# The setup phase's on-chip step tables: a separate buffer for the per-step block count

A Trainium2 kernel in raw Bass, reviewed for correctness before it was run.

## The reference

~~~python
import numpy as np
import jax
import jax.numpy as jnp
def _softmax(x, axis=-1):
    return jax.nn.softmax(x, axis=axis)
def _gelu(x):
    return jax.nn.gelu(x, approximate=True)
def _silu(x):
    return jax.nn.silu(x)
def _sigmoid(x):
    return jax.nn.sigmoid(x)
def _layernorm(x, axis=-1, eps=1e-05):
    m = jnp.mean(x, axis=axis, keepdims=True)
    v = jnp.var(x, axis=axis, keepdims=True)
    return (x - m) / jnp.sqrt(v + eps)
def _scatter_add(tgt, idx, src, axis=0):
    return tgt.at[idx].add(src)
def _segment_sum(src, seg, n):
    return jax.ops.segment_sum(src, seg, n)
kernel_name = 'mk_gnn_resnorm_d2_gnn_r16_f9fbe6'
def setup_inputs(seed: int=0):
    np.random.seed(seed)
    _w = jnp.asarray
    def _rec_inputs():
        import jax
        import jax.numpy as jnp
        _gk = jax.random.key(seed)
        x = -0.0002117 + 1 * jax.random.normal(jax.random.fold_in(_gk, 1), (6250, 256), jnp.float32)
        src = jax.random.randint(jax.random.fold_in(_gk, 2), (100000,), 0, 6250, jnp.int32)
        dst = jnp.minimum((6250 * jax.random.uniform(jax.random.fold_in(_gk, 3), (100000,)) ** 2.0).astype(jnp.int32), 99999)
        _o = jnp.argsort(dst, stable=True)
        src = src[_o]
        dst = dst[_o]
        edge_attr_194 = 0.000189139 + 1.00015 * jax.random.normal(jax.random.fold_in(_gk, 12), (100000, 194), jnp.float32)
        edge_weight = jax.random.uniform(jax.random.fold_in(_gk, 14), (100000,), jnp.float32, 0.0, 0.03125)
        return (x, src, dst, edge_attr_194, edge_weight)
    x, src, dst, edge_attr_194, edge_weight = _rec_inputs()
    def _L0_gnn_setup():
        import jax, jax.numpy as jnp
        import numpy as np
        N_NODES = 6250
        N_EDGES = 200000
        DIM = 256
        LEAKY_SLOPE = 0.2
        EPS = 1e-12
        key = jax.random.key(seed)
        ks = jax.random.split(key, 8)
        embeddings = jax.random.normal(ks[0], (N_NODES, DIM), dtype=jnp.float32)
        edge_src = jax.random.randint(ks[1], (N_EDGES,), 0, N_NODES, dtype=jnp.int32)
        edge_dst = jax.random.randint(ks[2], (N_EDGES,), 0, N_NODES, dtype=jnp.int32)
        edge_val = jax.random.uniform(ks[3], (N_EDGES,), dtype=jnp.float32) / 32.0
        scale = 1.0 / np.sqrt(DIM)
        W1 = jax.random.normal(ks[4], (DIM, DIM), dtype=jnp.float32) * scale
        b1 = jax.random.normal(ks[5], (DIM,), dtype=jnp.float32) * 0.01
        W2 = jax.random.normal(ks[6], (DIM, DIM), dtype=jnp.float32) * scale
        b2 = jax.random.normal(ks[7], (DIM,), dtype=jnp.float32) * 0.01
        return {'embeddings': embeddings, 'edge_src': edge_src, 'edge_dst': edge_dst, 'edge_val': edge_val, 'W1': W1, 'b1': b1, 'W2': W2, 'b2': b2}
    _L0_gnn_all = _L0_gnn_setup()
    _L0_gnn_in = {k: v for k, v in _L0_gnn_all.items() if k in ('W1', 'b1', 'W2', 'b2')}
    del _L0_gnn_all
    def _L1_gnn_setup():
        import jax, jax.numpy as jnp
        import numpy as np
        N = 3125
        E = 15625
        IN = 256
        OUT = 256
        H = 4
        C = OUT // H
        MSG = 128
        TIME = 64
        ED = MSG + TIME + 2
        def _glorot(k, shape):
            return (jax.random.normal(k, shape, jnp.float32) / np.sqrt(shape[0])).astype(jnp.float32)
        def _tconv(x, src, dst, edge_attr, Wq, bq, Wk, bk, Wv, bv, We, Ws, bs):
            n = x.shape[0]
            q = (x @ Wq + bq).reshape(n, H, C)
            k = (x @ Wk + bk).reshape(n, H, C)
            v = (x @ Wv + bv).reshape(n, H, C)
            e = (edge_attr @ We).reshape(-1, H, C)
            kj = k[src] + e
            vj = v[src] + e
            logits = jnp.einsum('ehc,ehc->eh', q[dst], kj) / np.sqrt(C)
            m = jax.lax.stop_gradient(jax.ops.segment_max(logits, dst, num_segments=n))
            ex = jnp.exp(logits - m[dst])
            denom = jax.ops.segment_sum(ex, dst, num_segments=n)
            a = ex / (denom[dst] + 1e-16)
            agg = jax.ops.segment_sum(vj * a[:, :, None], dst, num_segments=n)
            return agg.reshape(n, H * C) + x @ Ws + bs
        ks = jax.random.split(jax.random.key(seed), 16)
        z = lambda: jnp.zeros((H * C,), jnp.float32)
        inp = {'x': jax.random.normal(ks[0], (N, IN), jnp.float32), 'edge_index': jax.random.randint(ks[1], (2, E), 0, N), 'edge_attr': jax.random.normal(ks[2], (E, ED), jnp.float32), 'Wq1': _glorot(ks[3], (IN, H * C)), 'bq1': z(), 'Wk1': _glorot(ks[4], (IN, H * C)), 'bk1': z(), 'Wv1': _glorot(ks[5], (IN, H * C)), 'bv1': z(), 'We1': _glorot(ks[6], (ED, H * C)), 'Ws1': _glorot(ks[7], (IN, H * C)), 'bs1': z(), 'Wq2': _glorot(ks[8], (OUT, H * C)), 'bq2': z(), 'Wk2': _glorot(ks[9], (OUT, H * C)), 'bk2': z(), 'Wv2': _glorot(ks[10], (OUT, H * C)), 'bv2': z(), 'We2': _glorot(ks[11], (ED, H * C)), 'Ws2': _glorot(ks[12], (OUT, H * C)), 'bs2': z()}
        return inp
    _L1_gnn_all = _L1_gnn_setup()
    _L1_gnn_in = {k: v for k, v in _L1_gnn_all.items() if k in ('Wq1', 'bq1', 'Wk1', 'bk1', 'Wv1', 'bv1', 'We1', 'Ws1', 'bs1', 'Wq2', 'bq2', 'Wk2', 'bk2', 'Wv2', 'bv2', 'We2', 'Ws2', 'bs2')}
    del _L1_gnn_all
    return {'x': x, 'src': src, 'dst': dst, 'edge_attr_194': edge_attr_194, 'edge_weight': edge_weight, 'L0_gnn_W1': _L0_gnn_in['W1'], 'L0_gnn_b1': _L0_gnn_in['b1'], 'L0_gnn_W2': _L0_gnn_in['W2'], 'L0_gnn_b2': _L0_gnn_in['b2'], 'L1_gnn_Wq1': _L1_gnn_in['Wq1'], 'L1_gnn_bq1': _L1_gnn_in['bq1'], 'L1_gnn_Wk1': _L1_gnn_in['Wk1'], 'L1_gnn_bk1': _L1_gnn_in['bk1'], 'L1_gnn_Wv1': _L1_gnn_in['Wv1'], 'L1_gnn_bv1': _L1_gnn_in['bv1'], 'L1_gnn_We1': _L1_gnn_in['We1'], 'L1_gnn_Ws1': _L1_gnn_in['Ws1'], 'L1_gnn_bs1': _L1_gnn_in['bs1'], 'L1_gnn_Wq2': _L1_gnn_in['Wq2'], 'L1_gnn_bq2': _L1_gnn_in['bq2'], 'L1_gnn_Wk2': _L1_gnn_in['Wk2'], 'L1_gnn_bk2': _L1_gnn_in['bk2'], 'L1_gnn_Wv2': _L1_gnn_in['Wv2'], 'L1_gnn_bv2': _L1_gnn_in['bv2'], 'L1_gnn_We2': _L1_gnn_in['We2'], 'L1_gnn_Ws2': _L1_gnn_in['Ws2'], 'L1_gnn_bs2': _L1_gnn_in['bs2']}
def reference(x, src, dst, edge_attr_194, edge_weight, L0_gnn_W1, L0_gnn_b1, L0_gnn_W2, L0_gnn_b2, L1_gnn_Wq1, L1_gnn_bq1, L1_gnn_Wk1, L1_gnn_bk1, L1_gnn_Wv1, L1_gnn_bv1, L1_gnn_We1, L1_gnn_Ws1, L1_gnn_bs1, L1_gnn_Wq2, L1_gnn_bq2, L1_gnn_Wk2, L1_gnn_bk2, L1_gnn_Wv2, L1_gnn_bv2, L1_gnn_We2, L1_gnn_Ws2, L1_gnn_bs2):
    import jax
    import jax.numpy as jnp
    def _L0_gnn_ref(embeddings, edge_src, edge_dst, edge_val, W1, b1, W2, b2):
        import jax, jax.numpy as jnp
        import numpy as np
        N_NODES = 6250
        N_EDGES = 200000
        DIM = 256
        LEAKY_SLOPE = 0.2
        EPS = 1e-12
        ego_emb = embeddings @ W1.T + b1
        messages = edge_val[:, None] * embeddings[edge_src]
        neighbor_emb = jax.ops.segment_sum(messages, edge_dst, num_segments=embeddings.shape[0])
        interaction_emb = neighbor_emb * embeddings
        side_emb = (neighbor_emb + interaction_emb) @ W2.T + b2
        out = ego_emb + side_emb
        out = jnp.where(out >= 0, out, LEAKY_SLOPE * out)
        norm = jnp.sqrt(jnp.sum(out * out, axis=1, keepdims=True))
        return out / jnp.maximum(norm, EPS)
    def _L1_gnn_ref(x, edge_index, edge_attr, Wq1, bq1, Wk1, bk1, Wv1, bv1, We1, Ws1, bs1, Wq2, bq2, Wk2, bk2, Wv2, bv2, We2, Ws2, bs2):
        import jax, jax.numpy as jnp
        import numpy as np
        N = 3125
        E = 15625
        IN = 256
        OUT = 256
        H = 4
        C = OUT // H
        MSG = 128
        TIME = 64
        ED = MSG + TIME + 2
        def _glorot(k, shape):
            return (jax.random.normal(k, shape, jnp.float32) / np.sqrt(shape[0])).astype(jnp.float32)
        def _tconv(x, src, dst, edge_attr, Wq, bq, Wk, bk, Wv, bv, We, Ws, bs):
            n = x.shape[0]
            q = (x @ Wq + bq).reshape(n, H, C)
            k = (x @ Wk + bk).reshape(n, H, C)
            v = (x @ Wv + bv).reshape(n, H, C)
            e = (edge_attr @ We).reshape(-1, H, C)
            kj = k[src] + e
            vj = v[src] + e
            logits = jnp.einsum('ehc,ehc->eh', q[dst], kj) / np.sqrt(C)
            m = jax.lax.stop_gradient(jax.ops.segment_max(logits, dst, num_segments=n))
            ex = jnp.exp(logits - m[dst])
            denom = jax.ops.segment_sum(ex, dst, num_segments=n)
            a = ex / (denom[dst] + 1e-16)
            agg = jax.ops.segment_sum(vj * a[:, :, None], dst, num_segments=n)
            return agg.reshape(n, H * C) + x @ Ws + bs
        src, dst = (edge_index[0], edge_index[1])
        h = jax.nn.relu(_tconv(x, src, dst, edge_attr, Wq1, bq1, Wk1, bk1, Wv1, bv1, We1, Ws1, bs1))
        return _tconv(h, src, dst, edge_attr, Wq2, bq2, Wk2, bk2, Wv2, bv2, We2, Ws2, bs2)
    edge_index = jnp.stack([src, dst])
    x = _layernorm(x + _L0_gnn_ref(x, src, dst, edge_weight, L0_gnn_W1, L0_gnn_b1, L0_gnn_W2, L0_gnn_b2), axis=-1)
    x = _layernorm(x + _L1_gnn_ref(x, edge_index, edge_attr_194, L1_gnn_Wq1, L1_gnn_bq1, L1_gnn_Wk1, L1_gnn_bk1, L1_gnn_Wv1, L1_gnn_bv1, L1_gnn_We1, L1_gnn_Ws1, L1_gnn_bs1, L1_gnn_Wq2, L1_gnn_bq2, L1_gnn_Wk2, L1_gnn_bk2, L1_gnn_Wv2, L1_gnn_bv2, L1_gnn_We2, L1_gnn_Ws2, L1_gnn_bs2), axis=-1)
    return x
_drawn_inputs = setup_inputs
def setup_inputs(seed=0):
    import zlib
    import numpy as np
    out = dict(_drawn_inputs(seed))
    spreads = {'L1_gnn_bq1': (0.0, 0.1),
     'L1_gnn_bk1': (0.0, 2.0),
     'L1_gnn_bv1': (0.0, 0.1),
     'L1_gnn_bs1': (0.0, 0.1),
     'L1_gnn_bq2': (0.0, 0.1),
     'L1_gnn_bk2': (0.0, 2.0),
     'L1_gnn_bv2': (0.0, 0.1),
     'L1_gnn_bs2': (0.0, 0.1)}
    factors = {'edge_weight': 8.0,
     'L0_gnn_b1': 64.0,
     'L0_gnn_W2': 8.0,
     'L0_gnn_b2': 64.0,
     'L0_gnn_W1': 4.484}
    for name, (base, spread) in spreads.items():
        noise = np.random.default_rng([zlib.crc32(name.encode()), seed]).standard_normal(out[name].shape)
        drawn = base * np.exp(spread * noise) if base else spread * noise
        out[name] = jnp.asarray(drawn.astype(out[name].dtype))
    for name, factor in factors.items():
        out[name] = (out[name] * factor).astype(out[name].dtype)
    return out
~~~

## The kernel before

This version failed with a data race:

~~~text
RaceCondition: Single-core race (core 0)
WRITE(setup_moved) without proper synchronization with prior op READ(setup_moved) which is DVE instruction #30, but this WRITE is only synchronized with DVE instructions through #28.
Prior Instruction I-289 : DVE TensorScalarPtr out=[dt.float32@setup_quad_set+21:[[28, 128], [1, 7]]] in=[dt.float32@setup_moved_set:[[7, 128], [1, 7]], 782] op0=AluOpType.min reverse0=False op1=AluOpType.bypass reverse1=False apply_transpose=False is_tensor_scalar_addr=False is_scalar_tensor_tensor=False is_tensor_tensor_scan=False negate_second_output=False  update:S[setup_quad_set]++1
Current Instruction I-290 : DVE TensorReduce out=[dt.float32@setup_moved_set:[[7, 128], [1, 7]]] in=[dt.float32@setup_past_set:[[343, 128], [49, 7], [1, 49]]] op=AluOpType.add axis=AxisListType.X  update:S[setup_reckoned]++1
~~~

Parts that the change does not touch are left out, as marked.

~~~python
from contextlib import ExitStack
import numpy as np
import concourse.bass as bass
from concourse import mybir
P = 128
D = 256
H = 4
C = D // H
KD = D // P
HV = C + 1
VALS = H * HV
BATCH = 16
ROWS = 32
RW = H * ROWS
BIG = float(2.0 ** 100)
LEAKY = 0.2
NORM_EPS = 1e-12
LN_EPS = 1e-5
SUM_EPS = 1e-16
NODE_AHEAD = 5
NOWHERE = 8191
F32 = mybir.dt.float32
BF16 = mybir.dt.bfloat16
I32 = mybir.dt.int32
ALU = mybir.AluOpType
ACT = mybir.ActivationFunctionType
AXIS = mybir.AxisListType
class Shapes:
    def __init__(self, nodes, edges, attrs):
        self.nodes, self.edges, self.attrs = nodes, edges, attrs
        self.blocks = -(-nodes // P)
        self.rows = self.blocks * P
        self.full_tiles = -(-edges // P)
        self.tiles = self.full_tiles + 1
        self.steps = -(-(self.full_tiles + self.blocks) // BATCH) * BATCH
        self.groups = -(-self.steps // P)
        self.table = self.groups * P
        self.batches = self.steps // BATCH
        self.ka = -(-attrs // 32) * 16
        assert nodes <= NOWHERE and self.blocks + 1 <= P
class Phase:
    def __init__(self, nc, name):
        self.nc, self.name, self.stack = nc, name, ExitStack()
        self.signals = []
    def __enter__(self):
        self.stack.__enter__()
        return self
    def sb(self, name, shape, dtype=F32):
        return self.stack.enter_context(self.nc.sbuf_tensor(f"{self.name}_{name}", shape, dtype))
    def psum(self, name):
        return self.stack.enter_context(self.nc.psum_tensor(f"{self.name}_{name}", [P, 512], F32))
    def sem(self, name):
        self.signals.append(self.nc.alloc_semaphore(name=f"{self.name}_{name}"))
        return self.signals[-1]
    def sems(self, name, n):
        return [self.sem(f"{name}{i}") for i in range(n)]
    def __exit__(self, *said):
        self.nc.all_engine_barrier()
        self.nc.clear_and_free_semaphores(self.signals)
        self.nc.all_engine_barrier()
        return self.stack.__exit__(*said)
def rows_of(table, index):
    return dict(in_=table, in_offset=bass.IndirectOffsetOnAxis(ap=index, axis=0))
class Numbers:
    def __init__(self, e, name, row, most):
        self.e, self.row, self.most = e, row, most
        self.regs = [e.alloc_register(name=f"{name}{n}") for n in range(4)]
    def at(self, i):
        if i % 4 == 0:
            self.e.load(self.regs, self.row[0:1, i:i + 4])
        return self.e.snap(self.regs[i % 4], min_val=0, max_val=self.most)
def tables(nc, keep, t, s, pens, locals16, singles):
    G, B, S = s.groups, s.blocks, s.table
    B1 = B + 1
    k = {}
    def sb(name, shape, dtype=F32):
        k[name] = keep.enter_context(nc.sbuf_tensor(name, shape, dtype))
        return k[name]
    ident = sb("ident", [P, P])
    iota = sb("iota", [P, P])
    own = sb("own", [P, 1])
    src = sb("src", [P, S], I32)
    local = sb("local", [P, S])
    weight = sb("weight", [P, S])
    tile_row = sb("tile_row", [1, S], I32)
    acc_row = sb("acc_row", [1, S], I32)
    q_row = sb("q_row", [1, S], I32)
    goes_on = sb("goes_on", [1, s.batches])
    acc = sb("acc", [P, B * VALS])
    sb("q", [P, B * D])
    with Phase(nc, "setup") as ph:
        firsts_i = ph.sb("firsts_i", [B1, s.tiles], I32)
        firsts = ph.sb("firsts", [B1, s.tiles])
        below = ph.sb("below", [B1, s.tiles])
        bound = ph.sb("bound", [P, 1])
        step_no = ph.sb("step_no", [P, G])
        col = ph.sb("col", [B1, 4])
        tile_i = ph.sb("tile_i", [B1, 1], I32)
        cut_i = ph.sb("cut_i", [B1, P], I32)
        cut = ph.sb("cut", [B1, P])
        start_wide = ph.sb("start_wide", [B1, P])
        begin = ph.sb("begin", [P, B1])
        part = ph.sb("part", [P, B1], I32)
        low = ph.sb("low", [P, B1])
        high = ph.sb("high", [P, B1])
        count = ph.sb("count", [P, B])
        upto = ph.sb("upto", [P, B])
        shift = ph.sb("shift", [P, B])
        delta = ph.sb("delta", [P, B])
        past = ph.sb("past", [P, G, B])
        past_by = ph.sb("past_by", [P, G, B])
        quad = ph.sb("quad", [P, 4, G])
        moved = ph.sb("moved", [P, G])
        base = ph.sb("base", [P, G])
        tile_of = ph.sb("tile_of", [P, G], I32)
        dst_i = ph.sb("dst_i", [P, G, P], I32)
        src_i = ph.sb("src_i", [P, G, P], I32)
        w = ph.sb("w", [P, G, P])
        dst = ph.sb("dst", [P, G, P])
        src_f = ph.sb("src_f", [P, G, P])
        loc = ph.sb("loc", [P, G, P])
        loc16 = ph.sb("loc16", [P, G, P], BF16)
        pen = ph.sb("pen", [P, G, P - 1])
        quad_rows = ph.sb("quad_rows", [4 * G, P])
        quads = ph.sb("quads", [1, 4, S])
        link = ph.sb("link", [1, S + 1])
        same = ph.sb("same", [1, S])
        link_pen = ph.sb("link_pen", [1, S + 1])
        single = ph.sb("single", [1, 2, S])
        spread, quad_up = ph.psum("spread"), ph.psum("quad_up")
        turned = [ph.psum("turned0"), ph.psum("turned1")]
        quad_table = nc.dram_tensor("quad_table", [4 * G, P], F32, kind="Internal").ap()
        firsts_got, cut_got, rows_got = ph.sem("firsts_got"), ph.sem("cut_got"), ph.sems("rows_got", G)
        ident_made, counted_off, acc_clear = ph.sem("ident_made"), ph.sem("counted_off"), ph.sem("acc_clear")
        tiles_found, starts_made, starts_spread, reckoned = (
            ph.sem(n) for n in ("tiles_found", "starts_made", "starts_spread", "reckoned"))
        floated, located, penned, turn_done, src_taken, others_taken = (
            ph.sem(n) for n in ("floated", "located", "penned", "turn_done", "src_taken", "others_taken"))
        quad_set, quad_turned, quad_down, quad_stored, quads_got = (
            ph.sem(n) for n in ("quad_set", "quad_turned", "quad_down", "quad_stored", "quads_got"))
        linked, stored = ph.sem("linked"), ph.sem("stored")
        with nc.Block() as block:
            @block.sync
            def _(e):
                e.dma_start(firsts_i[:], t["dst_first"].to_broadcast([B1, s.tiles])).then_inc(firsts_got, 16)
                for g in range(G):
                    e.wait_ge(located, 2 * g + 2)
                    e.dma_start(locals16[g * P:(g + 1) * P, :], loc16[:, g, :]).then_inc(stored, 16)
                    e.wait_ge(penned, 2 * g + 2)
                    e.dma_start(pens[g * P:(g + 1) * P, 1:P], pen[:, g, :]).then_inc(stored, 16)
                e.wait_ge(quad_down, 1)
                e.dma_start(quad_table, quad_rows[:]).then_inc(quad_stored, 16)
                e.wait_ge(quad_stored, 16)
                e.dma_start(quads[:].rearrange("p a s -> p (a s)"),
                            quad_table.rearrange("a s -> (a s)").unsqueeze(0)).then_inc(quads_got, 16)
                e.wait_ge(linked, 6)
                e.dma_start(pens[:, 0:1].rearrange("s o -> o s"), link_pen[:, 0:S], allow_slow_non_contiguous=True).then_inc(stored, 16)
                e.dma_start(pens[:, P:P + 1].rearrange("s o -> o s"), link_pen[:, 1:S + 1],
                            allow_slow_non_contiguous=True).then_inc(stored, 16)
                e.wait_ge(linked, 9)
                e.dma_start(singles.unsqueeze(0), single[:]).then_inc(stored, 16)
                e.wait_ge(stored, 16 * (2 * G + 3))
            @block.gpsimd
            def _(e):
                e.iota(bound[:], pattern=[[0, 1]], base=0, channel_multiplier=P,
                       allow_small_or_imprecise_dtypes=True).then_inc(counted_off, 1)
                e.iota(step_no[:], pattern=[[P, G]], base=0, channel_multiplier=1,
                       allow_small_or_imprecise_dtypes=True).then_inc(counted_off, 1)
                e.iota(iota[:], pattern=[[1, P]], base=0, channel_multiplier=0,
                       allow_small_or_imprecise_dtypes=True).then_inc(counted_off, 1)
                e.iota(own[:], pattern=[[0, 1]], base=0, channel_multiplier=1,
                       allow_small_or_imprecise_dtypes=True).then_inc(counted_off, 1)
                e.memset(ident[:], 0.0).then_inc(ident_made, 1)
                e.wait_ge(ident_made, 1)
                e.affine_select(out=ident[:], in_=ident[:], compare_op=ALU.not_equal, fill=1.0, base=0,
                                pattern=[[-1, P]], channel_multiplier=1).then_inc(ident_made, 1)
                e.wait_ge(tiles_found, 5)
                e.indirect_dma_start(out=cut_i[:], out_offset=None,
                                     **rows_of(t["dst_tiles"], tile_i[:, 0:1])).then_inc(cut_got, 16)
                e.wait_ge(reckoned, 20)
                for g in range(G):
                    e.indirect_dma_start(out=dst_i[:, g, :], out_offset=None,
                                         **rows_of(t["dst_tiles"], tile_of[:, g:g + 1])).then_inc(rows_got[g], 16)
                    e.indirect_dma_start(out=src_i[:, g, :], out_offset=None,
                                         **rows_of(t["src_tiles"], tile_of[:, g:g + 1])).then_inc(rows_got[g], 16)
                    e.indirect_dma_start(out=w[:, g, :], out_offset=None,
                                         **rows_of(t["weight_tiles"], tile_of[:, g:g + 1])).then_inc(rows_got[g], 16)
                e.memset(acc[:], 0.0).then_inc(acc_clear, 1)
                e.wait_ge(acc_clear, 1)
            @block.tensor
            def _(e):
                e.wait_ge(ident_made, 2)
                e.wait_ge(starts_made, 4)
                e.matmul(spread[:, 0:B1], start_wide[:], ident[0:B1, 0:B1], start=True, stop=True).then_inc(starts_spread, 1)
                for g in range(G):
                    if g >= 2:
                        e.wait_ge(src_taken, g - 1)
                        e.wait_ge(others_taken, 2 * g - 2)
                    e.wait_ge(rows_got[g], 48)
                    e.wait_ge(floated, 2 * g + 2)
                    e.wait_ge(located, 2 * g + 1)
                    e.transpose(turned[g % 2][:, 0:P], src_f[:, g, :], ident[:])
                    e.transpose(turned[g % 2][:, P:2 * P], loc[:, g, :], ident[:])
                    e.transpose(turned[g % 2][:, 2 * P:3 * P], w[:, g, :], ident[:]).then_inc(turn_done, 1)
                e.wait_ge(quad_set, 2 * G + 2)
                e.transpose(quad_up[0:4 * G, 0:P], quad[:].rearrange("p a g -> p (a g)"), ident[:]).then_inc(quad_turned, 1)
            @block.vector
            def _(e):
                e.wait_ge(firsts_got, 16)
                e.tensor_copy(firsts[:], firsts_i[:]).then_inc(tiles_found, 1)
                e.wait_ge(counted_off, 4)
                e.wait_ge(tiles_found, 1)
                e.tensor_scalar(below[:], firsts[:], bound[0:B1, 0:1], None, ALU.is_lt).then_inc(tiles_found, 1)
                e.wait_ge(tiles_found, 2)
                e.tensor_reduce(col[:, 0:1], below[:], AXIS.X, ALU.add).then_inc(tiles_found, 1)
                e.wait_ge(tiles_found, 3)
                e.tensor_scalar(col[:, 1:2], col[:, 0:1], -1.0, 0.0, ALU.add, ALU.max).then_inc(tiles_found, 1)
                e.wait_ge(tiles_found, 4)
                e.tensor_copy(tile_i[:], col[:, 1:2]).then_inc(tiles_found, 1)
                e.wait_ge(cut_got, 16)
                e.tensor_copy(cut[:], cut_i[:]).then_inc(starts_made, 1)
                e.wait_ge(starts_made, 1)
                e.tensor_scalar(start_wide[:], cut[:], bound[0:B1, 0:1], None, ALU.is_lt).then_inc(starts_made, 1)
                e.wait_ge(starts_made, 2)
                e.tensor_reduce(col[:, 2:3], start_wide[:], AXIS.X, ALU.add).then_inc(starts_made, 1)
                e.wait_ge(starts_made, 3)
                e.scalar_tensor_tensor(start_wide[:], col[:, 1:2].to_broadcast([B1, P]), float(P),
                                       col[:, 2:3].to_broadcast([B1, P]), ALU.mult, ALU.add).then_inc(starts_made, 1)
                e.wait_ge(starts_spread, 1)
                e.tensor_copy(begin[:], spread[:, 0:B1]).then_inc(reckoned, 1)
                e.wait_ge(reckoned, 1)
                e.tensor_copy(part[:], begin[:]).then_inc(reckoned, 1)
                e.wait_ge(reckoned, 2)
                e.tensor_scalar(part[:], part[:], 7, None, ALU.arith_shift_right).then_inc(reckoned, 1)
                e.wait_ge(reckoned, 3)
                e.tensor_copy(low[:], part[:]).then_inc(reckoned, 1)
                e.wait_ge(reckoned, 4)
                e.tensor_scalar(part[:], begin[:], float(P - 1), None, ALU.add).then_inc(reckoned, 1)
                e.wait_ge(reckoned, 5)
                e.tensor_scalar(part[:], part[:], 7, None, ALU.arith_shift_right).then_inc(reckoned, 1)
                e.wait_ge(reckoned, 6)
                e.tensor_copy(high[:], part[:]).then_inc(reckoned, 1)
                e.tensor_tensor(count[:], begin[:, 1:], begin[:, 0:B], ALU.is_gt).then_inc(reckoned, 1)
                e.wait_ge(reckoned, 8)
                e.tensor_tensor(shift[:], high[:, 1:], low[:, 0:B], ALU.subtract).then_inc(reckoned, 1)
                e.wait_ge(reckoned, 9)
                e.tensor_tensor(count[:], count[:], shift[:], ALU.mult).then_inc(reckoned, 1)
                e.wait_ge(reckoned, 10)
                e.tensor_tensor_scan(upto[:], count[:], count[:], 0.0, ALU.add, ALU.bypass).then_inc(reckoned, 1)
                e.wait_ge(reckoned, 11)
                e.tensor_tensor(shift[:], low[:, 0:B], upto[:], ALU.subtract).then_inc(reckoned, 1)
                e.wait_ge(reckoned, 12)
                e.tensor_tensor(shift[:], shift[:], count[:], ALU.add).then_inc(reckoned, 1)
                e.memset(delta[:], float(2 * NOWHERE)).then_inc(reckoned, 1)
                e.wait_ge(reckoned, 14)
                e.tensor_tensor(delta[:, 0:B - 1], shift[:, 1:], shift[:, 0:B - 1], ALU.subtract).then_inc(reckoned, 1)
                e.tensor_tensor(past[:], upto[:].unsqueeze(1).to_broadcast([P, G, B]),
                                step_no[:].unsqueeze(2).to_broadcast([P, G, B]), ALU.is_le).then_inc(reckoned, 1)
                e.wait_ge(reckoned, 16)
                e.tensor_tensor(past_by[:], past[:], delta[:].unsqueeze(1).to_broadcast([P, G, B]), ALU.mult).then_inc(reckoned, 1)
                e.wait_ge(reckoned, 17)
                e.tensor_reduce(moved[:], past_by[:], AXIS.X, ALU.add).then_inc(reckoned, 1)
                e.wait_ge(reckoned, 18)
                e.tensor_tensor(moved[:], moved[:], step_no[:], ALU.add).then_inc(reckoned, 1)
                e.wait_ge(reckoned, 19)
                e.tensor_scalar(tile_of[:], moved[:], float(s.tiles - 1), None, ALU.min).then_inc(reckoned, 1)
                e.tensor_scalar(quad[:, 3, :], moved[:], float(s.tiles - 1), None, ALU.min).then_inc(quad_set, 1)
                e.tensor_reduce(moved[:], past[:], AXIS.X, ALU.add).then_inc(reckoned, 1)
                e.wait_ge(reckoned, 21)
                e.tensor_scalar(quad[:, 2, :], moved[:], float(B - 1), None, ALU.min).then_inc(quad_set, 1)
                e.tensor_scalar(base[:], moved[:], float(B - 1), float(-P), ALU.min, ALU.mult).then_inc(reckoned, 1)
                e.wait_ge(reckoned, 22)
                for g in range(G):
                    e.wait_ge(rows_got[g], 48)
                    e.tensor_copy(dst[:, g, :], dst_i[:, g, :]).then_inc(floated, 1)
                    e.tensor_copy(src_f[:, g, :], src_i[:, g, :]).then_inc(floated, 1)
                    e.wait_ge(floated, 2 * g + 2)
                    e.tensor_scalar(loc[:, g, :], dst[:, g, :], base[:, g:g + 1], None, ALU.add).then_inc(located, 1)
                    e.tensor_scalar(loc16[:, g, :], dst[:, g, :], base[:, g:g + 1], None, ALU.add).then_inc(located, 1)
                    e.tensor_tensor(pen[:, g, :], dst[:, g, 1:P], dst[:, g, 0:P - 1], ALU.not_equal).then_inc(penned, 1)
                    e.tensor_copy(quad[:, 0, g:g + 1], dst[:, g, 0:1]).then_inc(quad_set, 1)
                    e.tensor_copy(quad[:, 1, g:g + 1], dst[:, g, P - 1:P]).then_inc(quad_set, 1)
                    e.wait_ge(penned, 2 * g + 1)
                    e.tensor_scalar(pen[:, g, :], pen[:, g, :], -BIG, None, ALU.mult).then_inc(penned, 1)
                    e.wait_ge(turn_done, g + 1)
                    e.tensor_copy(src[:, g * P:(g + 1) * P], turned[g % 2][:, 0:P]).then_inc(src_taken, 1)
                e.wait_ge(quad_turned, 1)
                e.tensor_copy(quad_rows[:], quad_up[0:4 * G, 0:P]).then_inc(quad_down, 1)
                e.wait_ge(quads_got, 16)
                e.memset(link[:], 0.0).then_inc(linked, 1)
                e.tensor_tensor(same[:, 1:], quads[:, 2, 1:], quads[:, 2, 0:S - 1], ALU.is_equal).then_inc(linked, 1)
                e.wait_ge(linked, 2)
                e.tensor_tensor(link[:, 1:S], quads[:, 0, 1:], quads[:, 1, 0:S - 1], ALU.is_equal).then_inc(linked, 1)
                e.wait_ge(linked, 3)
                e.tensor_tensor(link[:, 1:S], link[:, 1:S], same[:, 1:], ALU.mult).then_inc(linked, 1)
                e.wait_ge(linked, 4)
                e.tensor_scalar(link_pen[:], link[:], -1.0, BIG, ALU.add, ALU.mult).then_inc(linked, 1)
                e.tensor_tensor(same[:], quads[:, 0, :], quads[:, 1, :], ALU.is_equal).then_inc(linked, 1)
                e.wait_ge(linked, 6)
                e.tensor_tensor(single[:, 0, :], same[:], link[:, 0:S], ALU.mult).then_inc(linked, 1)
                e.tensor_tensor(single[:, 1, :], same[:], link[:, 1:S + 1], ALU.mult).then_inc(linked, 1)
                e.wait_ge(linked, 8)
                e.tensor_scalar(single[:], single[:], -1.0, BIG, ALU.add, ALU.mult).then_inc(linked, 1)
                e.tensor_copy(goes_on[:], link[:, 0:s.steps].rearrange("p (j n) -> p j n", n=BATCH)[:, :, 0])
                e.tensor_copy(tile_row[:], quads[:, 3, :])
                e.tensor_scalar(acc_row[:], quads[:, 2, :], float(VALS), None, ALU.mult)
                e.tensor_scalar(q_row[:], quads[:, 2, :], float(D), None, ALU.mult)
            @block.scalar
            def _(e):
                for g in range(G):
                    e.wait_ge(turn_done, g + 1)
                    e.activation(local[:, g * P:(g + 1) * P], turned[g % 2][:, P:2 * P], ACT.Copy).then_inc(others_taken, 1)
                    e.activation(weight[:, g * P:(g + 1) * P], turned[g % 2][:, 2 * P:3 * P], ACT.Copy).then_inc(others_taken, 1)
    return k
class BlockProduct:
    def __init__(self, ph, s, cols, w, biases, table, psum):
        self.s, self.cols_table, self.table, self.psum = s, cols, table, psum
        self.w_table, self.biases = w, biases
        self.cols = ph.sb("block_cols", [P, 2, KD, P])
        self.w = ph.sb("block_w", [P, KD, D])
        self.bias = ph.sb("block_bias", [P, len(biases), D])
        self.rows = ph.sb("block_rows", [P, 2, D])
        self.cols_got, self.stored = ph.sems("block_cols_got", 2), ph.sems("block_stored", 2)
        self.w_got, self.bias_made, self.product_done, self.added = (
            ph.sem(n) for n in ("block_w_got", "block_bias_made", "block_product", "block_added"))
        self.due = {i: b for i in range(s.steps) for b in range(i * s.blocks // s.steps, (i + 1) * s.blocks // s.steps)}
    def load_weights(self, e):
        e.dma_start(self.w[:], self.w_table).then_inc(self.w_got, 16)
        for n, bias in enumerate(self.biases):
            e.dma_start(self.bias[:, n, :], bias.to_broadcast([P, D])).then_inc(self.w_got, 16)
        self.load(e, 0)
    def load(self, e, b):
        if b < self.s.blocks:
            if b >= 2:
                e.wait_ge(self.product_done, b - 1)
            e.dma_start(self.cols[:, b % 2, :, :], self.cols_table[:, :, b * P:(b + 1) * P]).then_inc(self.cols_got[b % 2], 16)
    def make_bias(self, e):
        e.wait_ge(self.w_got, 16 * (1 + len(self.biases)))
        for n in range(1, len(self.biases)):
            if n > 1:
                e.wait_ge(self.bias_made, n - 1)
            e.tensor_tensor(self.bias[:, 0, :], self.bias[:, 0, :], self.bias[:, n, :], ALU.add).then_inc(self.bias_made, 1)
    def multiply(self, e, b):
        if b == 0:
            e.wait_ge(self.w_got, 16 * (1 + len(self.biases)))
        e.wait_ge(self.cols_got[b % 2], 16 * (b // 2 + 1))
        if b:
            e.wait_ge(self.added, b)
        e.matmul(self.psum, self.cols[:, b % 2, 0, :], self.w[:, 0, :], start=True, stop=False)
        e.matmul(self.psum, self.cols[:, b % 2, 1, :], self.w[:, 1, :], start=False, stop=True).then_inc(self.product_done, 1)
    def add(self, e, b):
        e.wait_ge(self.product_done, b + 1)
        if b == 0 and len(self.biases) > 1:
            e.wait_ge(self.bias_made, len(self.biases) - 1)
        if b >= 2:
            e.wait_ge(self.stored[b % 2], 16 * (b // 2))
        e.tensor_tensor(self.rows[:, b % 2, :], self.psum, self.bias[:, 0, :], ALU.add).then_inc(self.added, 1)
    def store(self, e, b):
        e.wait_ge(self.added, b + 1)
        e.dma_start(self.table[b * P:(b + 1) * P, :], self.rows[:, b % 2, :]).then_inc(self.stored[b % 2], 16)
    def all_stored(self, e):
        for u in range(2):
            e.wait_ge(self.stored[u], 16 * ((self.s.blocks - u + 1) // 2))
def edge_pass_weighted(nc, k, t, s, own_table):
    T, AHEAD, R, SUMS = s.steps, 8, 6, 4
    with Phase(nc, "e0") as ph:
        x = ph.sb("x", [P, AHEAD, D])
        mask = ph.sb("mask", [P, R, P])
        own = BlockProduct(ph, s, t["x_cols"], t["w1"], [t["b1"], t["b2"]], own_table, ph.psum("own")[:, 0:D])
        sums = [ph.psum(f"sum{u}") for u in range(SUMS)]
        x_got = ph.sems("x_got", AHEAD)
        masked, summed, added = ph.sem("masked"), ph.sem("summed"), ph.sem("added")
        acc = k["acc"]
        with nc.Block() as block:
            @block.sync
            def _(e):
                own.load_weights(e)
                for i in range(T):
                    if i in own.due:
                        own.load(e, own.due[i] + 1)
                        own.store(e, own.due[i])
                own.all_stored(e)
            @block.gpsimd
            def _(e):
                for i in range(T):
                    if i >= AHEAD:
                        e.wait_ge(summed, i - AHEAD + 1)
                    e.indirect_dma_start(out=x[:, i % AHEAD, :], out_offset=None,
                                         **rows_of(t["x_rows"], k["src"][:, i:i + 1])).then_inc(x_got[i % AHEAD], 16)
            @block.tensor
            def _(e):
                for i in range(T):
                    if i in own.due:
                        own.multiply(e, own.due[i])
                    e.wait_ge(x_got[i % AHEAD], 16 * (i // AHEAD + 1))
                    e.wait_ge(masked, i + 1)
                    if i >= SUMS:
                        e.wait_ge(added, i - SUMS + 1)
                    e.matmul(sums[i % SUMS][:, 0:D], mask[:, i % R, :], x[:, i % AHEAD, :],
                             start=True, stop=True).then_inc(summed, 1)
            @block.vector
            def _(e):
                where = Numbers(e, "e0_where", k["acc_row"], (s.blocks - 1) * VALS)
                own.make_bias(e)
                for i in range(T + 3):
                    if i < T:
                        if i >= R:
                            e.wait_ge(summed, i - R + 1)
                        e.tensor_scalar(mask[:, i % R, :], k["iota"][:], k["local"][:, i:i + 1], k["weight"][:, i:i + 1],
                                        ALU.is_equal, ALU.mult).then_inc(masked, 1)
                    n = i - 3
                    if n >= 0:
                        rows = acc[:, bass.ds(where.at(n), D)]
                        e.wait_ge(summed, n + 1)
                        if n:
                            e.wait_ge(added, n)
                        e.tensor_tensor(rows, rows, sums[n % SUMS][:, 0:D], ALU.add).then_inc(added, 1)
                    if i in own.due:
                        own.add(e, own.due[i])
class NodeTools:
    def __init__(self, ph, n):
        self.n = n
        self.stats = ph.sb("stats", [P, n, 6])
        self.mv = ph.sb("mv", [P, n, 2])
        self.rs = ph.sb("rs", [P, n])
        self.eps = ph.sb("eps", [P, 1])
        self.eps_set, self.stats_done, self.spread_done, self.root_done, self.inverted, self.normal = (
            ph.sem(n) for n in ("eps_set", "stats_done", "spread_done", "root_done", "inverted", "normal"))
    def set_eps(self, e):
        e.memset(self.eps[:], LN_EPS).then_inc(self.eps_set, 1)
    def statistics(self, e, b, x):
        if b >= self.n:
            e.wait_ge(self.normal, b - self.n + 1)
        e.bn_stats(self.stats[:, b % self.n, :], x).then_inc(self.stats_done, 1)
    def spread(self, e, b):
        e.wait_ge(self.stats_done, b + 1)
# ... lines 437 to 447 left out
    def normalize(self, e, b, out, x):
        u = b % self.n
        e.wait_ge(self.inverted, b + 1)
        e.tensor_scalar(out, x, self.mv[:, u, 0:1], self.rs[:, u:u + 1], ALU.subtract, ALU.mult).then_inc(self.normal, 1)
class Turn:
    def __init__(self, ph, k, name):
# ... lines 454 to 466 left out
class Project:
    PARTS = (0, 2 * D), (2 * D, 3 * D)
# ... lines 469 to 519 left out
def node_pass_resnorm(nc, k, t, s, own_table, x1_table, kv_table, cols_table):
    B = s.blocks
    acc = k["acc"]
    with Phase(nc, "n0") as ph:
# ... lines 524 to 541 left out
        with nc.Block() as block:
# ... lines 543 to 593 left out
            def _(e):
                def neighbours(b):
# ... lines 596 to 598 left out
                    e.scalar_tensor_tensor(y[:, b % 2, :], x[:, b % NODE_AHEAD, :], 1.0, acc[:, b * VALS:b * VALS + D],
                                           ALU.add, ALU.mult).then_inc(y_done, 1)
                def leaky(b):
                    u = b % 2
# ... lines 603 to 606 left out
                    e.wait_ge(summed, b + 1)
                    e.scalar_tensor_tensor(o2[:, u, :], o[:, u, :], LEAKY, o[:, u, :], ALU.mult, ALU.max).then_inc(leaked, 1)
                def residual(b):
                    u = b % 2
# ... lines 611 to 615 left out
                    e.scalar_tensor_tensor(o[:, u, :], o2[:, u, :], ss[:, u:u + 1], x[:, b % NODE_AHEAD, :],
                                           ALU.mult, ALU.add).then_inc(scaled, 1)
                    e.wait_ge(scaled, b + 1)
                    tools.statistics(e, b, o[:, u, :])
# ... lines 620 to 658 left out
class ConvRows:
# ... lines 660 to 682 left out
    def divide(self, e, b):
        u = b % self.n
        e.wait_ge(self.flipped, b + 1)
        e.tensor_tensor(self.rows[:, u, :].rearrange("p (h c) -> p h c", h=H), self.sums(b)[:, :, 0:C],
                        self.rec[:, u, :].unsqueeze(2).to_broadcast([P, H, C]), ALU.mult).then_inc(self.divided, 1)
    def add(self, e, b):
        u, v = b % self.n, b % NODE_AHEAD
# ... lines 690 to 692 left out
def node_pass_hidden(nc, k, t, s, skip_table, kv_table, cols_table):
    B = s.blocks
# ... lines 695 to 751 left out
def node_pass_last(nc, k, t, s, skip_table, x1_table, out):
    B, N = s.blocks, 4
    with Phase(nc, "n2") as ph:
# ... lines 755 to 761 left out
        with nc.Block() as block:
            @block.sync
            def _(e):
# ... lines 765 to 772 left out
                for pair in pairs:
                    for b in pair:
                        n = min(P, s.nodes - b * P)
                        e.wait_ge(tools.normal, b + 1)
                        e.dma_start(out[b * P:b * P + n, :], y[0:n, b % N, :]).then_inc(out_stored[b % N], 16)
# ... lines 778 to 823 left out
def edge_pass_attention(nc, name, k, t, s, w_edge, kv_rows, pens, locals16, singles, skip_of):
    CH, QUAD = 8, 4
    STEPS = 9
    LAG = BATCH + STEPS
    NV, NG, NE, R = LAG + 4, 6, 6, 4
    T, batches = s.steps, s.batches
    ident, acc = k["ident"], k["acc"]
    with Phase(nc, name) as ph:
# ... lines 832 to 884 left out
        END = T + LAG + 3
        with nc.Block() as block:
# ... lines 887 to 940 left out
            def _(e):
# ... lines 942 to 1000 left out
                for i in range(END):
# ... lines 1002 to 1004 left out
                    if i in skip.due:
                        if i >= BATCH + 8:
                            e.wait_ge(ex_done, min((i - 8) // BATCH, batches))
                        if i >= BATCH + 6:
                            e.wait_ge(ends_down, min((i - 6) // BATCH, batches))
                        skip.multiply(e, skip.due[i])
                    j, step = step_at(i)
# ... lines 1012 to 1016 left out
            def _(e):
# ... lines 1018 to 1031 left out
                def logits(i):
# ... lines 1033 to 1046 left out
                    for h in range(H):
                        hs = slice(h * C, h * C + C)
                        dot = e.tensor_tensor_reduce(kj[:, i % 2, hs], kj[:, i % 2, hs], pe_q[i % 2][:, hs], 1.0, 0.0,
                                                     ALU.mult, ALU.add, logit[:, j % 2, h, r:r + 1])
                    dot.then_inc(dots_done, 1)
                def forward(j, initial):
# ... lines 1053 to 1056 left out
                def softmax(j, step):
# ... lines 1058 to 1092 left out
                    elif step == 7:
# ... lines 1094 to 1102 left out
                        e.tensor_scalar(scale[:, j % 2, :], scale[:, j % 2, :], k["goes_on"][:, j:j + 1], None,
                                        ALU.mult).then_inc(drop_done, 1)
                        e.tensor_copy(old[:], final)
                        e.wait_ge(outs_done, j + 1)
# ... lines 1107 to 1115 left out
                def add_sums(n):
# ... lines 1117 to 1120 left out
                    if n % BATCH == 0 and j:
# ... lines 1122 to 1125 left out
                        e.tensor_tensor(by_node, by_node, rescale[:].unsqueeze(2).to_broadcast([P, H, HV]),
                                        ALU.mult).then_inc(rescaled, 1)
                        e.wait_ge(rescaled, j)
                    e.wait_ge(summed, n + 1)
# ... lines 1130 to 1146 left out
            def _(e):
                for i in range(END):
                    j, step = step_at(i)
                    if step == 0:
                        e.wait_ge(flat_done, j + 1)
                        if j >= 2:
                            e.wait_ge(back_done, j - 1)
                        e.activation(lr[:, j % 2, :], flat, ACT.Copy, scale=1.0 / float(np.sqrt(C))).then_inc(lr_done, 1)
                    elif step == 6:
                        e.wait_ge(less_max, j + 1)
# ... lines 1157 to 1175 left out
def build(nc, t, s, out):
    def scratch(name, shape, dtype=F32):
        return nc.dram_tensor(name, shape, dtype, kind="Internal").ap()
# ... lines 1179 to 1226 left out
def kernel(**inputs):
# ... lines 1228 to 1231 left out
    t = {name: nc.dram_tensor(name, a.shape, mybir.dt.from_np(a.dtype), kind="ExternalInput").ap()
         for name, a in arrays.items()}
    out = nc.dram_tensor("out", (s.nodes, D), F32, kind="ExternalOutput").ap()
# ... lines 1235 to 1238 left out
~~~

## The change

The setup phase works out, for each of the padded steps, which tile of sorted edges it reads and which block of 128 nodes it serves. The shifted tile number stays in `moved`, and the number of finished blocks now has its own buffer, `before`. `quad[:, 2, :]` and `base` are derived from `before`. The reduction therefore no longer writes bytes that the two preceding tile-number instructions read.

~~~diff
--- before.py
+++ after.py
@@ -110,8 +110,9 @@
         past = ph.sb("past", [P, G, B])
         past_by = ph.sb("past_by", [P, G, B])
         quad = ph.sb("quad", [P, 4, G])
         moved = ph.sb("moved", [P, G])
+        before = ph.sb("before", [P, G])
         base = ph.sb("base", [P, G])
         tile_of = ph.sb("tile_of", [P, G], I32)
         dst_i = ph.sb("dst_i", [P, G, P], I32)
         src_i = ph.sb("src_i", [P, G, P], I32)
@@ -264,12 +265,12 @@
                 e.tensor_tensor(moved[:], moved[:], step_no[:], ALU.add).then_inc(reckoned, 1)
                 e.wait_ge(reckoned, 19)
                 e.tensor_scalar(tile_of[:], moved[:], float(s.tiles - 1), None, ALU.min).then_inc(reckoned, 1)
                 e.tensor_scalar(quad[:, 3, :], moved[:], float(s.tiles - 1), None, ALU.min).then_inc(quad_set, 1)
-                e.tensor_reduce(moved[:], past[:], AXIS.X, ALU.add).then_inc(reckoned, 1)
+                e.tensor_reduce(before[:], past[:], AXIS.X, ALU.add).then_inc(reckoned, 1)
                 e.wait_ge(reckoned, 21)
-                e.tensor_scalar(quad[:, 2, :], moved[:], float(B - 1), None, ALU.min).then_inc(quad_set, 1)
-                e.tensor_scalar(base[:], moved[:], float(B - 1), float(-P), ALU.min, ALU.mult).then_inc(reckoned, 1)
+                e.tensor_scalar(quad[:, 2, :], before[:], float(B - 1), None, ALU.min).then_inc(quad_set, 1)
+                e.tensor_scalar(base[:], before[:], float(B - 1), float(-P), ALU.min, ALU.mult).then_inc(reckoned, 1)
                 e.wait_ge(reckoned, 22)
                 for g in range(G):
                     e.wait_ge(rows_got[g], 48)
                     e.tensor_copy(dst[:, g, :], dst_i[:, g, :]).then_inc(floated, 1)
~~~

## The check

The check is the build for the chip, then a run in the instruction-level simulator with its race detector on. The run must end, and the outputs must be finite and agree with the reference within bounds. The ways it can end:

A. it passes
B. a data race: two accesses to the same memory (SBUF, PSUM or DRAM) that nothing orders, a PSUM bank conflict among them
C. a semaphore race: a wait that different increments can meet, or an increment or clear that is not ordered with a wait and can change what the wait sees
D. deadlock or hang: instructions wait on each other for ever, whether the build finds the cycle, the simulator stops, or the run times out
E. NaN or inf turns up in an output or on the way
F. wrong values: finite, but they differ from the reference by more than the check allows
G. a read of memory that was never written or still holds another tile's data, or an access out of bounds
H. the build refuses the kernel: no space, an operand or instruction that the hardware rules do not allow, or a check of the builder such as low-precision accumulation
I. the chip stops the program with an error

## The review, before the run

**Sizes.** 100000 edges give 782 full tiles. 6250 nodes give B = 49, so steps = 832, G = 7, S = 896 and 52 batches. `before` adds 28 bytes per partition. The setup phase and the persistent tables come to about 199 KB by my sum, against roughly 208 KB usable.

**The changed lines.** The reported hazard was a write of `moved` while `quad[:, 3, :]` was still reading it. `moved` is now written at `reckoned` 18 and 19 only, and nothing writes it after its two `min` readers.
- `before` has one writer, the reduction of `past`. `past` finished at 16, and the vector engine has already waited for 19.
- Counting increments: `tile_of` is 20, `before` 21, `base` 22. `wait_ge(reckoned, 21)` precedes both readers of `before`, and 22 precedes the loop that reads `base`.
- The gather's `wait_ge(reckoned, 20)` still means `tile_of`.

**Other same-engine hazards in setup.** The detector evidently wants write-after-read ordered on the vector engine too, so each rewritten buffer needs a look.
- `part` is rewritten after 4, when `low` has read it, and after 5.
- `shift` is rewritten after 11, past its reader at 10. `count` is rewritten in place after 9.
- `delta` is overwritten after its memset, at 14.
- `start_wide` is rewritten after `starts_made` 3.
- `pen` is scaled in place after `penned` 2g+1.
- `same` is rewritten after `linked` 4, which covers its last reader. `single` is scaled after 8.

No second unordered rewrite shows.

**Cross-engine counts.**
- `quad_set` reaches 2 + 2·7 = 16, the 2G+2 that the tensor engine waits for.
- `stored` totals 2G+3 = 17 DMAs, and only the full total is waited for.
- `rows_got[g]` takes three DMAs and waits for 48.
- `turned[g % 2]` is rewritten after `src_taken` g-1 and `others_taken` 2g-2, which cover trip g-2.
- `quad_table` is read back after `quad_stored` 16.

There is no waiting cycle: the vector engine signals `floated` and `located` before it waits for `turn_done`.

**Values.** `shift` is the low tile minus the exclusive count, and `moved` telescopes to the tile number. The last `delta` of 16382 sends spare steps to pad tile 782. `min(before, 48)` gives the block. `loc16` is exact where it must match 0..127, since bf16 rounding cannot bring an outside integer into that range.

**First edge pass.**
- The `x` slots are guarded by `summed` and a semaphore per slot.
- The six `mask` slots wait for `summed`, and the four sum banks wait for `added`.
- The accumulating adds chain on `added`.
- The `BlockProduct` slots hold 25 and 24 stores, as `all_stored` expects. The last due step is 831, inside the loop.

**Doubtful places.**
1. After `turn_done`, the vector engine copies `turned[g % 2][:, 0:P]` while the scalar engine reads columns P..3P of the same bank. Nothing orders the two. The Trainium skill's PSUM page counts read against read in one bank and quadrant as a collision. The bytes are disjoint and both are reads, so an ordinary race check stays quiet. A bank check that includes reads would not.
2. The last four vector writes (`goes_on`, `tile_row`, `acc_row`, `q_row`) carry no increment. They rely on the phase's `all_engine_barrier`, as the final scalar copies do. That holds if the barrier drains the engines.
3. The column stores into `pens` interleave with row stores in flight. The elements are disjoint, which is safe unless regions are compared by their hulls.
4. The node and attention passes are mostly out of view, and the earlier run stopped before reaching them. Visible pieces, such as `statistics` waiting for `normal` and `skip.multiply` waiting for `ex_done`, guard reuse deliberately.

The least trust goes to the shared `turned` bank in setup, then to the attention pass that cannot be read here. The reported race is closed, and no other definite fault was found in the visible code.

A 0.45, B 0.29, C 0.04, D 0.04, E 0.03, F 0.07, G 0.04, H 0.03, I 0.01

Forecast: A

## The result

The version failed with a data race.

~~~text
PsumBankConflict: PSUM bank conflict (core 0): Activation READ(setup_turned0) and the earlier DVE READ(setup_turned0) both use PSUM bank 2, partitions 0-31, and nothing orders them: the earlier instruction is DVE instruction #42 and engine Activation is only synchronized with DVE instructions through #36. Two engines may not access one 2048-byte PSUM bank within the same 32-partition quadrant at the same time, reads included and whether or not their bytes overlap (here partitions 0-127 on DVE and 0-127 on Activation): the bank is one single-ported RAM per partition and the hardware does not arbitrate. On trn2 the NEFF runs to completion and NRT reports TRAINIUM_NC_ERROR_TYPE_PSUM_COLLISION (NRT_EXEC_COMPLETED_WITH_ERR, code 1004), a colliding read can return corrupted data and a colliding Activation or DVE write is mostly dropped; measured for every pairing of a PE write, an Activation read or write and a DVE read or write in one block, clean across quadrants and across banks. Order the two with a semaphore wait, or put them on different banks. (neuron-cc's scheduler fences such pairs, in a pass concourse does not run; Tile serializes the accesses to each PSUM bank.)
Prior Instruction I-307 : DVE TensorCopy wait:S[setup_turn_done]>=1 out=[dt.int32@src_set:[[896, 128], [1, 128]]] in=[dt.float32@setup_turned0_set:[[512, 128], [1, 128]]]  update:S[setup_src_taken]++1
Current Instruction I-410 : ACT Activation wait:S[setup_turn_done]>=1 out=[dt.float32@local_set:[[896, 128], [1, 128]]] in=[dt.float32@setup_turned0_set+128:[[512, 128], [1, 128]], 0, 1, 0] func=ActivationFunctionType.Copy  update:S[setup_others_taken]++1
~~~

## The repair

A later version passed the same check. Against the failing version:

~~~diff
--- before.py
+++ after.py
@@ -124,18 +124,19 @@
         pen = ph.sb("pen", [P, G, P - 1])
         quad_rows = ph.sb("quad_rows", [4 * G, P])
         quads = ph.sb("quads", [1, 4, S])
         link = ph.sb("link", [1, S + 1])
         same = ph.sb("same", [1, S])
         link_pen = ph.sb("link_pen", [1, S + 1])
         single = ph.sb("single", [1, 2, S])
         spread, quad_up = ph.psum("spread"), ph.psum("quad_up")
         turned = [ph.psum("turned0"), ph.psum("turned1")]
+        turned_src = [ph.psum("turned_src0"), ph.psum("turned_src1")]
         quad_table = nc.dram_tensor("quad_table", [4 * G, P], F32, kind="Internal").ap()
         firsts_got, cut_got, rows_got = ph.sem("firsts_got"), ph.sem("cut_got"), ph.sems("rows_got", G)
         ident_made, counted_off, acc_clear = ph.sem("ident_made"), ph.sem("counted_off"), ph.sem("acc_clear")
         tiles_found, starts_made, starts_spread, reckoned = (
             ph.sem(n) for n in ("tiles_found", "starts_made", "starts_spread", "reckoned"))
         floated, located, penned, turn_done, src_taken, others_taken = (
             ph.sem(n) for n in ("floated", "located", "penned", "turn_done", "src_taken", "others_taken"))
         quad_set, quad_turned, quad_down, quad_stored, quads_got = (
             ph.sem(n) for n in ("quad_set", "quad_turned", "quad_down", "quad_stored", "quads_got"))
@@ -194,21 +195,21 @@
                 e.wait_ge(starts_made, 4)
                 e.matmul(spread[:, 0:B1], start_wide[:], ident[0:B1, 0:B1], start=True, stop=True).then_inc(starts_spread, 1)
                 for g in range(G):
                     if g >= 2:
                         e.wait_ge(src_taken, g - 1)
                         e.wait_ge(others_taken, 2 * g - 2)
                     e.wait_ge(rows_got[g], 48)
                     e.wait_ge(floated, 2 * g + 2)
                     e.wait_ge(located, 2 * g + 1)
-                    e.transpose(turned[g % 2][:, 0:P], src_f[:, g, :], ident[:])
-                    e.transpose(turned[g % 2][:, P:2 * P], loc[:, g, :], ident[:])
-                    e.transpose(turned[g % 2][:, 2 * P:3 * P], w[:, g, :], ident[:]).then_inc(turn_done, 1)
+                    e.transpose(turned_src[g % 2][:, 0:P], src_f[:, g, :], ident[:])
+                    e.transpose(turned[g % 2][:, 0:P], loc[:, g, :], ident[:])
+                    e.transpose(turned[g % 2][:, P:2 * P], w[:, g, :], ident[:]).then_inc(turn_done, 1)
                 e.wait_ge(quad_set, 2 * G + 2)
                 e.transpose(quad_up[0:4 * G, 0:P], quad[:].rearrange("p a g -> p (a g)"), ident[:]).then_inc(quad_turned, 1)
             @block.vector
             def _(e):
                 e.wait_ge(firsts_got, 16)
                 e.tensor_copy(firsts[:], firsts_i[:]).then_inc(tiles_found, 1)
                 e.wait_ge(counted_off, 4)
                 e.wait_ge(tiles_found, 1)
                 e.tensor_scalar(below[:], firsts[:], bound[0:B1, 0:1], None, ALU.is_lt).then_inc(tiles_found, 1)
@@ -278,19 +279,19 @@
                     e.wait_ge(floated, 2 * g + 2)
                     e.tensor_scalar(loc[:, g, :], dst[:, g, :], base[:, g:g + 1], None, ALU.add).then_inc(located, 1)
                     e.tensor_scalar(loc16[:, g, :], dst[:, g, :], base[:, g:g + 1], None, ALU.add).then_inc(located, 1)
                     e.tensor_tensor(pen[:, g, :], dst[:, g, 1:P], dst[:, g, 0:P - 1], ALU.not_equal).then_inc(penned, 1)
                     e.tensor_copy(quad[:, 0, g:g + 1], dst[:, g, 0:1]).then_inc(quad_set, 1)
                     e.tensor_copy(quad[:, 1, g:g + 1], dst[:, g, P - 1:P]).then_inc(quad_set, 1)
                     e.wait_ge(penned, 2 * g + 1)
                     e.tensor_scalar(pen[:, g, :], pen[:, g, :], -BIG, None, ALU.mult).then_inc(penned, 1)
                     e.wait_ge(turn_done, g + 1)
-                    e.tensor_copy(src[:, g * P:(g + 1) * P], turned[g % 2][:, 0:P]).then_inc(src_taken, 1)
+                    e.tensor_copy(src[:, g * P:(g + 1) * P], turned_src[g % 2][:, 0:P]).then_inc(src_taken, 1)
                 e.wait_ge(quad_turned, 1)
                 e.tensor_copy(quad_rows[:], quad_up[0:4 * G, 0:P]).then_inc(quad_down, 1)
                 e.wait_ge(quads_got, 16)
                 e.memset(link[:], 0.0).then_inc(linked, 1)
                 e.tensor_tensor(same[:, 1:], quads[:, 2, 1:], quads[:, 2, 0:S - 1], ALU.is_equal).then_inc(linked, 1)
                 e.wait_ge(linked, 2)
                 e.tensor_tensor(link[:, 1:S], quads[:, 0, 1:], quads[:, 1, 0:S - 1], ALU.is_equal).then_inc(linked, 1)
                 e.wait_ge(linked, 3)
                 e.tensor_tensor(link[:, 1:S], link[:, 1:S], same[:, 1:], ALU.mult).then_inc(linked, 1)
@@ -304,20 +305,20 @@
                 e.tensor_scalar(single[:], single[:], -1.0, BIG, ALU.add, ALU.mult).then_inc(linked, 1)
                 e.tensor_copy(goes_on[:], link[:, 0:s.steps].rearrange("p (j n) -> p j n", n=BATCH)[:, :, 0])
                 e.tensor_copy(tile_row[:], quads[:, 3, :])
                 e.tensor_scalar(acc_row[:], quads[:, 2, :], float(VALS), None, ALU.mult)
                 e.tensor_scalar(q_row[:], quads[:, 2, :], float(D), None, ALU.mult)
             @block.scalar
             def _(e):
                 for g in range(G):
                     e.wait_ge(turn_done, g + 1)
-                    e.activation(local[:, g * P:(g + 1) * P], turned[g % 2][:, P:2 * P], ACT.Copy).then_inc(others_taken, 1)
-                    e.activation(weight[:, g * P:(g + 1) * P], turned[g % 2][:, 2 * P:3 * P], ACT.Copy).then_inc(others_taken, 1)
+                    e.activation(local[:, g * P:(g + 1) * P], turned[g % 2][:, 0:P], ACT.Copy).then_inc(others_taken, 1)
+                    e.activation(weight[:, g * P:(g + 1) * P], turned[g % 2][:, P:2 * P], ACT.Copy).then_inc(others_taken, 1)
     return k
 class BlockProduct:
     def __init__(self, ph, s, cols, w, biases, table, psum):
         self.s, self.cols_table, self.table, self.psum = s, cols, table, psum
         self.w_table, self.biases = w, biases
         self.cols = ph.sb("block_cols", [P, 2, KD, P])
         self.w = ph.sb("block_w", [P, KD, D])
         self.bias = ph.sb("block_bias", [P, len(biases), D])
         self.rows = ph.sb("block_rows", [P, 2, D])
~~~

## Which parts matter

Each of these was run through the same check:

- only the part of the repair at lines 133 to 133 (from `quad_table = nc.dram_tensor("quad_table", [4 * G, P], F32, kind="Inter`) of the failing version: failed with a data race, as before
- only the part of the repair at lines 313 to 314 (from `e.activation(local[:, g * P:(g + 1) * P], turned[g % 2][:, P:2 * P], A`) of the failing version: failed with a data race, as before
- the repair without its part at lines 203 to 205 (from `e.transpose(turned[g % 2][:, 0:P], src_f[:, g, :], ident[:])`) of the failing version: read memory that it had not written, or went out of bounds ("RuntimeError: Attempt to read data for psum tensor setup_turned_src0 (id: 5) accessed memory that's uninitialized")
- the repair without its part at lines 287 to 287 (from `e.tensor_copy(src[:, g * P:(g + 1) * P], turned[g % 2][:, 0:P]).then_i`) of the failing version: failed with a data race, as before
- the repair without its part at lines 313 to 314 (from `e.activation(local[:, g * P:(g + 1) * P], turned[g % 2][:, P:2 * P], A`) of the failing version: read memory that it had not written, or went out of bounds ("RuntimeError: Attempt to read data for psum tensor setup_turned0 (id: 3) accessed memory that's uninitialized")

## Why

**The fault.** In each trip of the setup loop the tensor engine writes three transposes into one PSUM tensor, `turned[g % 2]`: columns 0:P, P:2P and 2P:3P. Only the last carries `.then_inc(turn_done, 1)`. Two engines then wait for the same event:

- the vector engine runs `e.wait_ge(turn_done, g + 1)` and then `e.tensor_copy(src[:, g * P:(g + 1) * P], turned[g % 2][:, 0:P])`;
- the scalar engine runs `e.wait_ge(turn_done, g + 1)` and then two activations that read `turned[g % 2][:, P:2 * P]` and `[:, 2 * P:3 * P]`.

`ph.psum` makes a `[P, 512]` fp32 tensor, exactly one 2 KiB bank. All three reads therefore use one bank on all 128 partitions. `src_taken` and `others_taken` are awaited only by the tensor engine, two trips later, so nothing orders the vector read against the scalar reads.

**The message.** Both instructions carry `wait:S[setup_turn_done]>=1`, so this is g = 0. The earlier report put the `quad[:, 3, :]` write at vector instruction #30. Counting on gives:

- #31 `before`, #32 `quad[:, 2, :]`, #33 `base`;
- #34 the `dst` copy, #35 the `src_f` copy, #36 `loc`;
- #37 `loc16`, #38 `pen`, #39 and #40 the two `quad` copies, #41 the scaled `pen`, #42 the `src` copy.

The tensor engine waited for `located` at 2g+1 = 1, which is #36. The scalar engine learns of the vector engine's progress only through `turn_done`, so it knows of #36 and not of #42. Those are the two numbers printed.

**The change and the fault.** The `before` buffer has no part in this. The earlier write-after-read report is gone, and the run got past #30. The conflicting lines were already in the earlier version, which stopped before them.

**The repair.** It adds two banks, `turned_src`. The `src_f` transpose and the vector copy move there, and `loc` and `w` stay in `turned` at columns 0:P and P:2P. In the loop over `g` the vector engine now reads only `turned_src` in PSUM and the scalar engine only `turned`, so the two share no bank there. This is a cure and does not merely silence the check. The tensor engine's waits on `src_taken` and `others_taken` still protect the reuse of each pair. Six banks of eight are in use.

**What the parts show.**

- The declaration alone left the race as before, since nothing used the new banks.
- Without line 287 the race stayed. The vector copy still read `turned`. It would also have taken `loc` for `src` (not run past the race).
- Without lines 203 to 205, `turned_src0` was read unwritten.
- Lines 313 to 314 alone left the race. Without them, `turned0` was read unwritten, because the second activation reads 2P:3P, which the moved transposes no longer fill. These lines only follow the column shift. Leaving `loc` and `w` at P:3P and moving only `src_f` should serve as well (not run).

A smaller cure in the code's own terms is `e.wait_ge(src_taken, g + 1)` in the scalar loop before its activations (not run). It would serialise the two engines, where the repair lets them run together.

The evidence does not show how many later trips would have been reported, because the check stopped at the first.

## On a chip

Yes, it can do harm wherever the two reads overlap in time, and one increment releases both. The Trainium skill's PSUM page measures ScalarE reads against VectorE reads in one bank and quadrant, even at disjoint columns: the error is raised, the run ends with status 1004, and the readers mostly get wrong data. Here that could corrupt `src`, `local` or `weight`; this kernel was not run on a chip.

## The review in hindsight

The review found the cause and chose another letter. Its first doubtful place names the vector copy and the scalar reads of the same `turned` bank, says that nothing orders the two, and cites the rule that read against read collides.

The step that went wrong is "The bytes are disjoint and both are reads, so an ordinary race check stays quiet." That may hold of a check that compares only bytes and writes, but the forecast leaned on this detector being one, without support and although ending B lists a PSUM bank conflict. The next sentence, "A bank check that includes reads would not", leaves the point open, yet A got 0.45 and B 0.29. A stated hardware rule broken on every trip of the loop should have counted as a definite fault, and the closing "no other definite fault was found in the visible code" contradicts the review's own finding.

The cross-engine section also checked `turned` only as writer against readers, through `src_taken` and `others_taken`. Asking which engine waits for those two semaphores would have shown there too that the readers are not ordered: only the tensor engine does. The two readers share `e.wait_ge(turn_done, g + 1)` and a tensor of exactly one bank.

The judgement that the `moved` race was closed was right, and so was giving the `turned` bank the least trust.

## What to carry to other kernels

For each PSUM bank, list every engine that touches it between two rewrites, reads included, and find a wait between each pair; disjoint columns do not separate two engines in one bank and quadrant. When one semaphore releases two different engines, give them results in different banks or chain one behind the other. After a repair for a reported race, look past the point where the earlier run stopped, since unchanged lines there have not yet been checked.
